# A change to a kernel

A Trainium2 kernel in Tile. Each change is traced through the code before it is run; then its result is given, and at the end why.

## The inputs

The reference program's inputs, by name, type and shape:

~~~text
x: float32 [16, 112, 256]
ctx_1024: float32 [16, 375, 256]
mask_BxS2_bf1: bool [16, 375]
mask_1x1xSxS2_ik1: int32 [1, 1, 112, 375]
g_xattn: float32 [4]
g_ffn: float32 [4]
L0_xattn_wq: float32 [256, 256]
L0_xattn_bq: float32 [256]
L0_xattn_wk: float32 [256, 256]
L0_xattn_bk: float32 [256]
L0_xattn_wv: float32 [256, 256]
L0_xattn_bv: float32 [256]
L0_xattn_ln_g: float32 [256]
L0_xattn_ln_b: float32 [256]
L0_xattn_kan_base_w: float32 [256, 256]
L0_xattn_kan_spline_w: float32 [256, 256, 8]
L0_xattn_kan_spline_scaler: float32 [256, 256]
L0_ffn_Wq: float32 [256, 256]
L0_ffn_routers: float32 [255, 256]
L0_ffn_leaf_keys: float32 [256, 256]
L0_ffn_leaf_values: float32 [256, 256]
L0_ffn_Wout_w: float32 [256, 256]
L0_ffn_Wout_b: float32 [256]
L1_xattn_Wq: float32 [1024, 256]
L1_xattn_Wkv: float32 [2048, 256]
L1_xattn_Wout: float32 [256, 1024]
L1_xattn_b_out: float32 [256]
L1_ffn_w1: float32 [8, 256, 128]
L1_ffn_b1: float32 [8, 128]
L1_ffn_w2: float32 [8, 128, 256]
L1_ffn_b2: float32 [8, 256]
L1_ffn_centroids: float32 [8, 256]
L1_ffn_w_route: float32 [8, 256]
L2_xattn_Wq: float32 [256, 256]
L2_xattn_bq: float32 [256]
L2_xattn_Wk: float32 [256, 256]
L2_xattn_bk: float32 [256]
L2_xattn_Wv: float32 [256, 256]
L2_xattn_bv: float32 [256]
L2_xattn_Wo: float32 [256, 256]
L2_xattn_bo: float32 [256]
L2_ffn_ln_w: float32 [256]
L2_ffn_Wg: float32 [256, 8]
L2_ffn_bg: float32 [8]
L2_ffn_W1a: float32 [8, 256, 1024]
L2_ffn_b1a: float32 [8, 1024]
L2_ffn_W1b: float32 [8, 256, 1024]
L2_ffn_b1b: float32 [8, 1024]
L2_ffn_W2: float32 [8, 1024, 256]
L2_ffn_b2: float32 [8, 256]
L3_xattn_Wq: float32 [256, 256]
L3_xattn_bq: float32 [256]
L3_xattn_Wk: float32 [256, 256]
L3_xattn_bk: float32 [256]
L3_xattn_Wv: float32 [256, 256]
L3_xattn_bv: float32 [256]
L3_xattn_Wo: float32 [256, 256]
L3_xattn_bo: float32 [256]
L3_ffn_w1: float32 [8, 704, 256]
L3_ffn_w2: float32 [8, 256, 704]
L3_ffn_w3: float32 [8, 704, 256]
L3_ffn_new_w1: float32 [1, 704, 256]
L3_ffn_new_w2: float32 [1, 256, 704]
L3_ffn_new_w3: float32 [1, 704, 256]
L3_ffn_gate_weight: float32 [8, 256]
L3_ffn_new_gate_weight: float32 [1, 256]
L3_ffn_gate_bias: float32 [1]
~~~

## The kernel

This version passes the check below. Parts that the changes do not touch are left out, as marked.

~~~python
from contextlib import ExitStack
import numpy as np
import concourse.bacc as bacc
import concourse.bass as bass
import concourse.tile as tile
from concourse import mybir
from concourse._compat import with_exitstack
from concourse.bass_utils import run_bass_kernel_spmd
from concourse.masks import make_identity, make_upper_triangular
F32 = mybir.dt.float32
U8 = mybir.dt.uint8
BF16 = mybir.dt.bfloat16
# ... lines 13 to 16 left out
PSUM = bass.MemoryType.PSUM
P = 128
NB, S, KV, D = 16, 112, 375, 256
KC = 125
T = NB * S
NT = T // P
HT = NT // 2
GT = 4 * S
# ... lines 25 to 36 left out
_COLS = {}
def _col_layout():
    at = 0
# ... lines 40 to 47 left out
NCOL = _col_layout()
_ROWS = {}
def _row_layout():
    at = 0
# ... lines 52 to 58 left out
NROW = _row_layout()
C_M8, C_M9, C_KT, C_COS, C_SIN = 0, 64, 145, 520, 632
C_CEN = 744
NCON = 752
@with_exitstack
def flamingo_kernel(ctx, tc, a, out):
    nc = tc.nc
    const = ctx.enter_context(tc.tile_pool(name="const", bufs=1))
# ... lines 67 to 69 left out
    filler, fill_pairs = [], False
    psum = None
    def banks(tag):
        return tc.tile_pool(name=f"{tag}ps", bufs=2, space=PSUM)
# ... lines 74 to 88 left out
        return psum.tile([P, 512], F32, tag="mm", name=name, bufs=1)
# ... lines 90 to 93 left out
    rows = const.tile([P, NROW], F32, name="rows")
    nc.scalar.dma_start(rows, a["rows"].partition_broadcast(P))
    cols = const.tile([P, NCOL], F32, name="cols")
# ... lines 97 to 109 left out
        at, n = _COLS[name]
        return cols[:, at + i:at + i + 1]
    def cmat(name, k, n):
        at, _ = _COLS[name]
        return cols[:, at + k * n:at + (k + 1) * n]
    def row(name, parts=P):
        at, n = _ROWS[name]
# ... lines 117 to 126 left out
    lnp = ctx.enter_context(tc.tile_pool(name="lnp", bufs=3))
# ... lines 128 to 137 left out
    def free(inst):
# ... lines 139 to 184 left out
    def norm_rows(n, bank, tr=None, act=True, scale_by=None, keep=None, h=None):
# ... lines 186 to 188 left out
        tp = bank(f"tp{n}")
        if len(tp.shape) == 2:
            tp = tp[:, :D].rearrange("p (c t) -> p c t", c=2)
        for c in range(2):
            (tr or nc.tensor.transpose)(tp[:, c, :], h[:, c * P:(c + 1) * P], ident)
        if scale_by is not None:
            for c in range(2):
                nc.scalar.activation(
                    hT[:, c, n * P:(n + 1) * P], tp[:, c, :], AF.Identity,
                    scale=col(scale_by, c),
# ... lines 199 to 206 left out
    def mm2(dst, lhs, rhs, mm=None):
        for k in range(2):
            (mm or nc.tensor.matmul)(dst, lhs(k), rhs(k), start=(k == 0), stop=(k == 1))
    def spin(dst, n, src=None, mm=None):
        for _ in range(n):
            (mm or nc.tensor.matmul)(
                dst, ident, rows[:, :dst.shape[1]] if src is None else src, start=True, stop=True
            )
    def gated_add(pool, n, ps, g, bias):
        src = ps
        if bias is not None:
            t = pool.tile([P, D], F32, tag="oadd", name=f"oadd{n}", bufs=2)
            nc.vector.tensor_tensor(t, ps, bias, ALU.add)
            src = t
        nc.vector.scalar_tensor_tensor(x[:, n, :], src, g, x[:, n, :], ALU.mult, ALU.add)
    first_cb = const.tile([P, 2, KV], F32, name="first_cb")
    def context(pool, tag, b, bufs=2):
        if b == 0 and tag in ("a0", "a1"):
            if tag == "a0":
                nc.sync.dma_start(first_cb, cv[:, :, :KV])
            return first_cb
        cb = pool.tile([P, 2, KV], F32, tag="cb", name=f"{tag}cb{b}", bufs=bufs)
        nc.sync.dma_start(cb, cv[:, :, b * KV:(b + 1) * KV])
        return cb
# ... lines 231 to 291 left out
    def attention8(pool, pp, tag, hd, nu, qb, wq, wk, wv, q_out, k_out, unit_done,
                   mask_of=None, beside=(), divide=True, on_act=False, by_act=(0, 1), first=None, extra=None, calm=None):
# ... lines 294 to 296 left out
        units = NB * nu
        made = {}
        def bank(name):
            return pp.tile([P, 512], F32, tag="fm", name=f"{tag}{name}", bufs=3)
        pin = tc.keep_in_program_order
        def mm(*args, **kw):
            pin(nc.tensor.matmul(*args, **kw))
        def tr(*args):
# ... lines 305 to 307 left out
        def both(dst, lhs, rhs):
            for k in range(2):
                mm(dst, lhs(k), rhs(k), start=(k == 0), stop=(k == 1))
        def kv_tasks(w):
            b, un = divmod(w, nu)
            def k_part(c, act):
                if c == 0:
                    if un == 0:
                        made["cb", b] = context(pool, tag, b)
                    made["kT", w] = pool.tile(
                        [P, nc_, KV], F32, tag="kT", name=f"{tag}kT{w}", bufs=2
                    )
                ps = bank(f"kps{w}_{c}")
                both(ps[:, :KV], lambda k: wk(k, un * nc_ + c), lambda k: made["cb", b][:, k, :])
                pin(k_out(made["kT", w][:, c, :], ps[:, :KV], c, act))
            def v_part(i, act):
                if i == 0:
                    made["v", w] = pool.tile([KC, 3, W], F32, tag="v", name=f"{tag}v{w}", bufs=3)
                ps = bank(f"vps{w}_{i}")
                both(ps[:KC, :W], lambda k: made["cb", b][:, k, i * KC:(i + 1) * KC],
                     lambda k: wv(k, un))
# ... lines 329 to 331 left out
        def q_tasks(G):
            n = qb * S
            def q_part(c, act):
                if c == 0:
                    made["qT", G] = pool.tile(
                        [P, nu * nc_, n], F32, tag="qT", name=f"{tag}qT{G}", bufs=2
                    )
                ps = bank(f"qps{G}_{c}")
                both(ps[:, :n], lambda k: wq(k, c), lambda k: hT[:, k, G * n:(G + 1) * n])
                pin(q_out(made["qT", G][:, c, :], ps[:, :n], c, G, act))
# ... lines 342 to 345 left out
        def scores(w, half):
            b, un = divmod(w, nu)
            if mask_of is not None and un == 0 and half == 0:
                made["nm"] = mask_of(b)
# ... lines 350 to 352 left out
            pe = pool.tile([S, 4, KV], F32, tag="pe", name=f"{tag}pe{w}_{half}", bufs=2)
            made["pe", w, half] = pe
            for p in range(2):
                sc = pp.tile([P, 2, 512], F32, tag="sc", name=f"{tag}sc{w}_{half}{p}", bufs=2)
                made["sc", p] = sc
                for j in range(2):
                    c, p0 = where(4 * half + 2 * p + j)
                    mm(sc[:S, j, :KV], made["qT", b // qb][p0:p0 + hd, un * nc_ + c, qs],
                       made["kT", w][p0:p0 + hd, c, :], start=True, stop=True)
            for p in range(2):
                sc = made["sc", p]
                mx = pool.tile([S, 2], F32, tag="mx", name=f"{tag}mx{w}_{half}{p}", bufs=3)
                made["mx", p] = mx
                if mask_of is None:
                    pin(nc.vector.tensor_reduce(mx, sc[:S, :, :KV], AX.X, ALU.max, negate=True))
                else:
                    for j in range(2):
                        pin(nc.vector.tensor_tensor_reduce(
                            pe[:, 2 * p + j, :], sc[:S, j, :KV], made["nm"], 1.0, FMAX, ALU.add,
                            ALU.min, mx[:, j:j + 1],
                        ))
        def exponentials(w, half, p):
            pe, sc, mx = made["pe", w, half], made["sc", p], made["mx", p]
            sums = made["sums", w][:, 4 * half + 2 * p:4 * half + 2 * p + 2]
            for j in range(2):
                e = pe[:, 2 * p + j, :]
                pin(nc.scalar.activation(
                    e, sc[:S, j, :KV] if mask_of is None else e, AF.Exp, bias=mx[:, j:j + 1],
# ... lines 381 to 389 left out
        def by_keys(w, half, p):
            pe = made["pe", w, half]
            if p == 0:
                made["pT", w, half] = pool.tile(
                    [KC, 4, 3 * S], F32, tag="pT", name=f"{tag}pT{w}_{half}", bufs=2
                )
            pT = made["pT", w, half]
            for h in (2 * p, 2 * p + 1):
                tp = bank(f"tp{w}_{half}{h}")
                for i in range(3):
                    tr(tp[:KC, i * S:(i + 1) * S], pe[:, h, i * KC:(i + 1) * KC], ident[:S, :S])
                copy(pT[:, h, :], tp[:KC, :3 * S], h in by_act)
        def values(w, half):
            if half == 0:
                made["po", w] = pp.tile([P, 512], F32, tag="po", name=f"{tag}po{w}", bufs=1)
            po, pT, v = made["po", w], made["pT", w, half], made["v", w]
            side = min(hc, 4)
            for h0 in range(0, 4, side):
                for i in range(3):
                    for h in range(h0, h0 + side):
                        hu = 4 * half + h
                        c, p0 = where(hu)
                        mm(po[p0:p0 + hd, c * S:(c + 1) * S], v[:, i, hu * hd:(hu + 1) * hd],
                           pT[:, h, i * S:(i + 1) * S], start=i == 0, stop=i == 2)
            if half == 1:
                b, un = divmod(w, nu)
                return unit_done(b, un, po, made["sums", w], bank, mm, tr)
# ... lines 417 to 419 left out
        for t in (first(bank, tr) if first else []) + q_tasks(0):
            t(False)
        beside = list(beside)
        late, asked = [], []
        steps = [(w, half) for w in range(units) for half in range(2)]
        group = nu * qb
        for s in range(len(steps) + 1):
            if s < len(steps):
                w, half = steps[s]
                if half == 0:
                    if w % group == 0 and w + group < units:
                        asked = q_tasks(w // group + 1)
                    n = -(-nu * nc_ // group)
                    if extra:
                        late += extra(w, bank, tr)
                    late += asked[:n]
                    asked = asked[n:]
                    if w + 1 < units:
# ... lines 438 to 458 left out
            for t in beside[:2]:
                t()
            beside = beside[2:]
            if calm:
                calm.pop(0)()
# ... lines 464 to 467 left out
    def to_slots(dst, src, second=nc.sync):
        for h in range(8):
            p0 = 32 * (h % 4)
            pin = free if second is nc.sync else pinned
            pin((second if h % 2 else nc.sync).dma_start(dst[p0:p0 + 16, h // 4::2, :], src[16 * h:16 * h + 16, :, :]))
    half_on = [(r // 16) * 16 + (r + 8) % 16 for r in range(32)]
    def rotary_parts(pool, tag, dst, src, cos, sin, sign, pin=free):
        rot = []
        def shuffle():
            rot.append(pool.tile(list(src.shape), F32, tag="rot", name=f"rot{tag}", bufs=1))
            pin(nc.vector.stream_shuffle(rot[0], src, half_on))
        return [
            shuffle,
            lambda: pin(nc.vector.scalar_tensor_tensor(
                rot[0], rot[0], sign, sin, ALU.mult, ALU.mult)),
            lambda: pin(nc.vector.scalar_tensor_tensor(dst, src, sign, cos, ALU.mult, ALU.mult)),
            lambda: pin(nc.vector.tensor_tensor(dst, dst, rot[0], ALU.add)),
        ]
    def kv_store(tag):
        k = dram.tile([NB, P, 2, KV], F32, name=f"{tag}ks")
        v = dram.tile([NB, KC, 3, 512], F32, name=f"{tag}vs")
        return k, v
# ... lines 490 to 517 stand in the diff
                    held["kp"] = ps_pair(f"{tag}kps{b}")
                ps = held["kp"][:, c, :]
            else:
                ps = ps_pt(f"{tag}kps{b}_{c}")
            kc = held["kc"]
# ... lines 523 to 529 stand in the diff
                    held["vp"] = ps_pair(f"{tag}vps{b}")
                ps = held["vp"][:, i0 // 2, :]
            else:
                ps = (ps_o if n == 2 else ps_mm)(f"{tag}vps{b}_{i0}")
            for i in range(n):
                mm2(ps[:KC, i * D:(i + 1) * D],
                    lambda k: held["cb"][:, k, (i0 + i) * KC:(i0 + i + 1) * KC], wv)
            vt = vts[b % 2]
            nc.scalar.copy(
                vt[:, i0:i0 + n, :, :16],
# ... lines 540 to 546 stand in the diff
                     lambda b=b: v_part(b, 0, 2), lambda b=b: v_part(b, 2, 1)]
        return todo
    empty = const.tile([P, D], F32, name="empty")
    nc.vector.memset(empty, 0.0)
    def query_slots(pool, tag):
        return pool.tile([P, 4, T], F32, name=f"{tag}qT", bufs=1)
    def zero_slots(qT, G):
        pinned(nc.vector.memset(qT[:, :, G * GT:(G + 1) * GT], 0.0))
    def k_tiles(pool, tag):
        return [pool.tile([P, 4, KV], F32, name=f"{tag}kT{i}", bufs=1) for i in range(3)]
    def v_tiles(pool, tag):
        return [pool.tile([KC, 3, 512], F32, name=f"{tag}v{i}", bufs=1) for i in range(3)]
    def load_k(kTs, store, b):
        to_slots(kTs[b % 3], store[0][b])
    def load_v(vs_, store, b):
        pinned(nc.sync.dma_start(vs_[b % 3], store[1][b]))
    def first_keys(kTs, store):
        for t in kTs:
            pinned(nc.vector.memset(t, 1.0))
        for b in range(2):
            load_k(kTs, store, b)
    def query_group(pool, tag, qT, wq, q_out, G, ps=None, mm=None, later=None):
        qc = pool.tile([P, 2, GT], F32, tag="qc", name=f"{tag}qc{G}", bufs=2)
        if ps is None:
            ps = ps_pair(f"{tag}qps{G}")
        for c in range(2):
            mm2(ps[:, c, :GT], lambda k: wq(k, c), lambda k: hT[:, k, G * GT:(G + 1) * GT], mm)
        todo = list(q_out(qc, ps, G) or ())
        todo.append(lambda: to_slots(
            qT[:, :, G * GT:(G + 1) * GT], qc, nc.sync if mm else nc.scalar))
# ... lines 577 to 581 left out
    def moments_at(*at):
        return lambda *_: moments(*at, pinned)
    def roots_at(*at):
        return lambda *_: roots(*at, pinned)
    hs = {}
    def scaled_at(n):
        return lambda *_: hs.update({n + i: scaled(n + i, pinned) for i in range(2)})
    def rows_at(n, m=2, scale_by=None):
        def task(room, three, mm, tr):
            ps = room()
            for i in range(m):
                norm_rows(n + i, lambda _: ps[:, 2 * i:2 * i + 2, :], tr, scale_by=scale_by,
                          h=hs.pop(n + i))
        return task
    both = const.tile([P, NT, 16], F32, name="both")
    class Outcome:
        def __init__(self, wo, g, rms, scale_by, w, E, bias, store, with_x):
            self.wo, self.g, self.rms, self.scale_by = wo, g, rms, scale_by
            self.w, self.E, self.bias, self.store, self.with_x = w, E, bias, store, with_x
        def add(self, n, ps, mm=None, pin=free):
            for i in range(2):
                for c in range(2):
                    mm2(ps[:, 2 * i + c, :], lambda k: hT[:, k, (n + i) * P:(n + i + 1) * P],
                        lambda k: self.wo[:, k, c * P:(c + 1) * P], mm)
            xs = x[:, n:n + 2, :].rearrange("p i (c d) -> p (i c) d", c=2)
            pin(nc.vector.scalar_tensor_tensor(xs, ps, self.g, xs, ALU.mult, ALU.add))
        def scale(self, i, pin=free):
            hs[i] = scaled(i, pin)
            nc.sync.dma_start(self.store[0][i * P:(i + 1) * P, :], hs[i])
            if self.with_x:
                nc.sync.dma_start(self.store[1][i * P:(i + 1) * P, :], x[:, i, :])
        def route(self, n, ps, mm=None, pin=free):
            E = self.E
            for i in range(2):
                for k in range(2):
                    (mm or nc.tensor.matmul)(
                        ps[:, 16 * i:16 * i + E], hT[:, k, (n + i) * P:(n + i + 1) * P],
                        self.w(k), start=k == 0, stop=k == 1,
                    )
            pin(nc.vector.tensor_tensor(
# ... lines 622 to 643 stand in the diff
            self.parts[i]()
        def rest(self, tag, bias):
            n = NT - 2
            ps = ps_pair(f"{tag}ops").rearrange("p i (j d) -> p (i j) d", d=P)[:, 2:6, :]
            self.add(n, ps)
            bias[n // 2]()
            moments(n, 2)
            roots(n, 2, rms=self.rms)
            for i in range(n, n + 2):
# ... lines 653 to 661 stand in the diff
            for t in ts:
                nc.vector.memset(t, fill)
            return ts
        mxs = fixed([S, 4, 32], "mx", 3, 0.0)
        mi = pp.tile([P, 512], F32, name=f"{tag}mi", bufs=1)
        M_MX, M_PO, M_OD, M_OT, M_END = 0, S, 2 * S, 2 * S + P, 3 * S + P
        tiles = {}
        def mm(*args, **kw):
            tc.keep_in_program_order(nc.tensor.matmul(*args, **kw))
        def tr(*args):
            tc.keep_in_program_order(nc.tensor.transpose(*args))
        def cols_of(b):
            return slice(b * S, (b + 1) * S)
        def scores(u):
            b, gr = divmod(u, 4)
            kT, mx = kTs[b % 3], mxs[u % 3]
            sc = tiles["sc"] = pp.tile([P, 4, 512], F32, tag="sS", name=f"{tag}sc{u}", bufs=1)
            for j in range(4):
                p0 = 32 * j
                mm(sc[:S, j, :KV], qT[p0:p0 + 32, gr, cols_of(b)], kT[p0:p0 + 32, gr, :],
                   start=True, stop=True)
            for j in range(spins[0] if u < 6 else 0):
                spin(sc[:, j % 4, KV + 1:KV + 1 + P], 1, None, mm)
            if nm is None:
                pinned(nc.vector.tensor_reduce(mx[:, :, 16], sc[:S, :, :KV], AX.X, ALU.min))
            else:
                for j in range(4):
                    ms = pool.tile([S, KV], F32, tag="ms", name=f"{tag}ms{u}_{j}", bufs=2)
                    pinned(nc.vector.tensor_tensor_reduce(
                        ms, sc[:S, j, :KV], nm, 1.0, FMAX, ALU.add, ALU.min, mx[:, j, 16:17]
                    ))
        def maxima(u):
            b, gr = divmod(u, 4)
            tr(mi[:, M_MX:M_MX + S], mxs[u % 3].rearrange("p h r -> p (h r)"), ident[:S, :S])
            qa = pool.tile([P, S], F32, tag="qa", name=f"{tag}qa{u}", bufs=3)
            nc.vector.tensor_tensor(
                qa, mi[:, M_MX:M_MX + S], qT[:, gr, cols_of(b)], ALU.subtract
            )
            tiles["qa", u] = qa
        def by_keys(r):
            heads = range(3 * r, min(3 * r + 3, 4 * units))
            n = len(heads)
            st = pp.tile([P, 3, 512], F32, tag="sT", name=f"{tag}st{r}", bufs=1)
            if maskT is not None:
                for i in range(n):
                    mm(st[:KC, i, :3 * S], ident_b[:KC, :KC], maskT, start=True, stop=False)
            for c in range(3):
                for i, h in enumerate(heads):
                    kT, qa, p0 = kTs[h // 16 % 3], tiles["qa", h // 4], 32 * (h % 4)
                    mm(st[:KC, i, c * S:(c + 1) * S],
                       kT[p0:p0 + 32, h // 4 % 4, c * KC:(c + 1) * KC], qa[p0:p0 + 32, :],
                       start=maskT is None, stop=maskT is None or c == 2)
            pT = pool.tile([KC, 3, 3 * S], F32, tag="pT", name=f"{tag}pT{r}", bufs=4)
            nc.scalar.activation(pT[:, :n, :], st[:KC, :n, :3 * S], AF.Exp)
            tiles["pT", r] = pT
        def values(u):
            v = vs_[u // 4 % 3]
            for c in range(3):
                for h in range(4 * u, 4 * u + 4):
                    p0, hb = 32 * (h % 4), h % 16
                    mm(mi[p0:p0 + 32, M_PO:M_PO + S], v[:, c, 32 * hb:32 * hb + 32],
                       tiles["pT", h // 3][:, h % 3, c * S:(c + 1) * S],
# ... lines 724 to 726 left out
            tiles["od", u] = od
        def by_queries(u):
            tr(mi[:S, M_OD:M_OD + P], tiles["od", u], ident)
        def normalise(u):
# ... lines 731 to 733 left out
            if u % 2 == 0:
                tiles["o", u // 2] = pool.tile([S, P], F32, tag="o", name=f"{tag}o{u}", bufs=2)
            o = tiles["o", u // 2][:, u % 2 * 64:u % 2 * 64 + 64]
# ... lines 737 to 739 left out
            )
        def by_rows(w):
            b, c = divmod(w, 2)
            tr(mi[:, M_OT:M_OT + S], tiles["o", w], ident[:S, :S])
            nc.scalar.copy(oT[:, c, cols_of(b)], mi[:, M_OT:M_OT + S])
        rounds = {}
        for r in range(-(-4 * units // 3)):
            k, i = divmod(r, 4)
            rounds[3 * k + (2, 3, 4, 4)[i], (1, 1, 0, 1)[i]] = r
        if spins[1]:
            sc = pp.tile([P, 4, 512], F32, tag="sS", name=f"{tag}spin", bufs=1)
            spin(sc[:, 0, :], spins[1], None, mm)
        for s in range(units + 6):
# ... lines 753 to 776 stand in the diff
                t()
            if s % 4 == 2 and b + 2 < NB:
                load_k(kTs, store, b + 2)
            if s % 4 == 3 and b + 2 < NB:
                if b == 0:
                    pinned(nc.vector.memset(vs_[2][:, 0, :1], 0.0))
                load_v(vs_, store, b + 2)
    def outcome_bias(pool, tag, wo, bv_at, bias, g):
        bvc = pool.tile([P, 2], F32, name=f"{tag}bvc", bufs=1)
        nc.sync.dma_start(bvc, a["rows"][bv_at:bv_at + D].rearrange("(c p) -> p c", p=P))
        ps = ps_mm(f"{tag}bias")
        mm2(ps[:, :D], lambda k: bvc[:, k:k + 1].to_broadcast([P, P]), lambda k: wo[:, k, :])
        brow = pool.tile([P, D], F32, name=f"{tag}brow", bufs=1)
        nc.vector.tensor_tensor(brow, ps[:, :D], row(bias), ALU.add)
# ... lines 791 to 819 left out
    def row_store(tag):
        rs = dram.tile([T + P, D], F32, name=f"{tag}rows")
# ... lines 822 to 825 left out
    def dispatch(pool, keep, tag, one, two, gates, n_e):
# ... lines 827 to 847 left out
        if not filler:
# ... lines 849 to 916 left out
        if filler:
            fill(len(filler))
# ... lines 919 to 937 left out
    def expert_blocks(
        pool, keep, tag, n_e, weights, chunks, biased, ei, tok, gs, dst, scale_by=None, hooks=None,
    ):
        rs, acc = dst
        nf = len(chunks)
        def block(b):
            e = nc.values_load(
                ei[0:1, b:b + 1], engines=[mybir.EngineType.SP], min_val=0, max_val=n_e - 1,
                skip_runtime_bounds_check_because="clamped to n_e - 1; a count is not negative",
            )
            wa, wb, w2, bias = weights(e, b)
# ... lines 949 to 963 left out
            for c in range(2):
                src = tp[:, c * BK:(c + 1) * BK]
                if scale_by is None:
                    nc.vector.tensor_copy(xT[:, c, :], src)
                else:
                    nc.vector.tensor_scalar(xT[:, c, :], src, col(scale_by, c), None, ALU.mult)
            hid = pool.tile([P, nf, BK], F32, tag="hid", name=f"{tag}hid{b}", bufs=2)
            for f2 in range(0, nf, 2):
                ab = ps_pair(f"{tag}ab{b}_{f2}")
# ... lines 973 to 977 left out
                for f in range(f2, min(f2 + 2, nf)):
                    fn = chunks[f][1]
                    pa, pb = (ab[:fn, f - f2, j * BK:(j + 1) * BK] for j in range(2))
                    s = pool.tile([P, BK], F32, tag="gs", name=f"{tag}gs{b}_{f}", bufs=3)
                    if biased:
                        nc.scalar.activation(s[:fn], pa, AF.Silu, bias=bias(0, f))
                        nc.vector.scalar_tensor_tensor(
                            hid[:fn, f, :], pb, bias(1, f), s[:fn], ALU.add, ALU.mult
# ... lines 986 to 991 left out
            for i in range(2):
                for f, (f0, fn) in enumerate(chunks):
# ... lines 994 to 1001 left out
            for t in (hooks or {}).get(b, ()):
# ... lines 1003 to 1025 left out
    with tc.tile_pool(name="yT", bufs=1) as yTp:
        yT = yTp.tile([P, 2, T], F32, name="yT")
        wq, wk, wv, wbase = (w3(w_l0, i * 512, D) for i in range(4))
        with tc.tile_pool(name="l0x", bufs=2) as pool:
            bqv = pool.tile([P, 2], F32, name="bqv", bufs=1)
            at = _ROWS["bv0"][0]
            nc.scalar.dma_start(bqv, a["rows"][at:at + D].rearrange("(c p) -> p c", p=P))
            nc.vector.tensor_tensor(
                bqv, bqv, cols[:, _COLS["bq0"][0]:_COLS["bq0"][0] + 2], ALU.add
# ... lines 1035 to 1037 left out
            y = pool.tile([S, NB, D], F32, name="y", bufs=1)
            ready, calm, made0 = [], [], []
            ymv = pool.tile([S, NB, 2], F32, name="ymv", bufs=1)
            yrs = pool.tile([S, NB], F32, name="yrs", bufs=1)
            def q_out0(dst, ps, c, G, act):
                if c == 0:
                    res[G] = pool.tile([P, 2, GT], F32, tag="res", name=f"res{G}", bufs=2)
                tc.keep_in_program_order(
                    nc.scalar.activation(res[G][:, c, :], ps, AF.Identity, bias=bqv[:, c:c + 1])
# ... lines 1047 to 1050 left out
            def k_out0(dst, ps, c, act):
                if act:
                    return nc.scalar.activation(dst, ps, AF.Identity, bias=col("bk0", c))
                return nc.vector.tensor_scalar(dst, ps, col("bk0", c), None, ALU.add)
            def unit_done0(b, un, po, sums, bank, mm, tr):
                made0[:] = bank, tr
# ... lines 1057 to 1059 left out
                def by_queries(act):
                    ps = bank(f"yps{b}")
                    for i, src in enumerate((yo, res[b // 4][:, :, qs])):
                        for c in range(2):
                            at = i * D + c * P
                            tr(ps[:S, at:at + P], src[:, c, :], ident)
# ... lines 1066 to 1073 left out
                    calm.append(lambda: stats_of_y(b))
                    for f, last in ends.items():
                        if last == b:
                            at = slice(f, b + 1)
                            calm.append(lambda: inv_sqrt(
# ... lines 1079 to 1095 left out
            def turned_y(b):
                bank, tr = made0
# ... lines 1098 to 1107 left out
            behind = [(4, 5, 6), (7, 8), (9, 10), (11, 12), (13,)]
# ... lines 1109 to 1111 left out
            with tc.tile_pool(name="a0ps", bufs=1, space=PSUM) as pp:
                attention8(
# ... lines 1114 to 1116 left out
                    first=lambda bank, tr: norm0(-1, bank, tr), extra=norm0, calm=calm,
# ... lines 1118 to 1130 left out
        kv_at = kv_stage.enter_context(tc.tile_pool(name="kv2", bufs=2, side="right"))
# ... lines 1132 to 1144 left out
        with tc.tile_pool(name="kan", bufs=2) as pool:
            two_col = pool.tile([P, 1], F32, name="two_col", bufs=1)
            nc.vector.memset(two_col, 2.0)
            for t0 in range(0, T, 256):
# ... lines 1149 to 1160 left out
                for j in range(8):
                    u = pool.tile([P, 512], F32, tag="u", name=f"u{t0}_{j}", bufs=3)
                    nc.scalar.activation(
                        u.rearrange("p (c t) -> p c t", c=2), yb, AF.Abs,
                        bias=con[:, C_CEN + j:C_CEN + j + 1], scale=2.5,
                    )
                    ab = pool.tile([P, 2, 512], F32, tag="ab", name=f"ab{t0}_{j}", bufs=3)
                    nc.vector.tensor_scalar(ab[:, 1, :], u, -1.0, 0.0, ALU.add, ALU.min)
                    nc.scalar.activation(ab[:, 0, :], u, AF.Relu, bias=two_col, scale=-1.0)
                    sq = pool.tile([P, 2, 512], F32, tag="sq", name=f"sq{t0}_{j}", bufs=2)
                    nc.scalar.activation(sq, ab, AF.Square)
                    nc.vector.tensor_tensor(ab, ab, sq, ALU.mult)
                    sp = pool.tile([P, 2, 256], F32, tag="sp", name=f"sp{t0}_{j}", bufs=3)
                    nc.vector.scalar_tensor_tensor(
                        sp.rearrange("p c t -> p (c t)"), ab[:, 1, :], 4.0, ab[:, 0, :],
                        ALU.mult, ALU.add,
                    )
                    add_terms(sp, lambda c: w_sp[c][:, j * D:(j + 1) * D], False, j == 7)
# ... lines 1179 to 1193 left out
    nc.sync.dma_start(first_cb, cv[:, :, :KV])
    w_l1x = [load_w(n) for n in ("w_l1q", "w_l1k", "w_l1v", "w_l1o")]
    with tc.tile_pool(name="l0f", bufs=1) as pool:
        for half in range(2):
            qT = pool.tile([P, 2, HT * P], F32, tag="qT", name=f"fq{half}")
            gl = pool.tile([P, HT, 2 * P], F32, tag="gl", name=f"gl{half}")
            gr = pool.tile([P, HT, 2 * P], F32, tag="gr", name=f"gr{half}")
            for s0 in range(0, HT * P, GT):
                for c in range(2):
                    ps = ps_mm(f"fqp{half}_{s0}_{c}")
# ... lines 1204 to 1206 left out
                    nc.vector.tensor_copy(qT[:, c, s0:s0 + GT], ps[:, :GT])
            for n in range(HT):
                ps = ps_pt(f"fg{half}_{n}")
                mm2(ps[:, :255], lambda k: qT[:, k, n * P:(n + 1) * P], lambda k: wr[:, k, :255])
# ... lines 1211 to 1216 left out
            lp = [
                pool.tile([P, HT, 2 * P], F32, tag=f"lp{i}", name=f"lp{half}_{i}") for i in range(2)
# ... lines 1219 to 1232 left out
            for c in range(2):
                for n0 in range(0, HT, 4):
                    m = min(4, HT - n0)
                    tp = ps_pt(f"ltp{half}_{c}_{n0}")
# ... lines 1237 to 1242 left out
            for s0 in range(0, HT * P, GT):
                for c in range(2):
                    ps = ps_mm(f"frp{half}_{s0}_{c}")
# ... lines 1246 to 1248 left out
            for n in range(HT):
                ps = ps_pt(f"fop{half}_{n}")
# ... lines 1251 to 1256 left out
    fill(len(filler))
# ... lines 1258 to 1271 left out
    def route1(n, bank, mm=nc.tensor.matmul):
        ps = bank(f"r1_{n}")
        for k in range(2):
            mm(ps[:, :16], hT[:, k, n * P:(n + 1) * P], wr1[:, k, :], start=k == 0, stop=k == 1)
        nc.vector.tensor_copy(both[:, n, :], ps[:, :16])
    stage.close()
    with tc.tile_pool(name="l1x", bufs=2) as pool, tc.tile_pool(
        name="a1ps", bufs=1, space=PSUM
    ) as pp:
        wq, wk, wv = (w.rearrange("p (k n) -> p k n", k=2) for w in w_l1x[:3])
        wo = w_l1x[3].rearrange("p (k n) -> p k n", k=8)
        def mask1(b):
            mu = pool.tile([S, KV], U8, tag="mu", name=f"mu{b}", bufs=2)
            nc.sync.dma_start(mu, a["mask1"][b].partition_broadcast(S))
            nm = pool.tile([S, KV], F32, tag="nm", name=f"nm{b}", bufs=2)
            nc.vector.tensor_scalar(nm, mu, -FMAX, FMAX, ALU.mult, ALU.add)
            return nm
        def q_out1(dst, ps, c, G, act):
# ... lines 1290 to 1296 left out
        def key_rotations(pool):
            tabs = pool.tile([P, 2, KV], F32, name="tabs", bufs=1)
            for h in range(8):
                for i in range(2):
                    nc.gpsimd.dma_start(
                        tabs[16 * h:16 * h + 16, i, :],
                        a["con"][16 * i:16 * i + 16, C_KT:C_KT + KV],
                    )
            held = {}
            def start(b, c):
                held[b, c] = pool.tile([P, KV], F32, tag="kraw", name=f"kraw{b}_{c}", bufs=3)
                nc.gpsimd.dma_start(held[b, c], store_kv2[0][b, :, c, :])
            def turn(b, c):
                k = held[b, c]
                for part in rotary_parts(
                        pool, f"k{b}_{c}", k, k, tabs[:, 0, :], tabs[:, 1, :], 1.0, pinned):
                    part()
                nc.gpsimd.dma_start(kr_store[b, :, c, :], k)
            todo, halves = [], [(b, c) for b in range(NB) for c in range(2)]
            for h in halves[:2]:
                start(*h)
            for i, h in enumerate(halves):
                ahead = halves[i + 2:i + 3]
                parts = [(n, i // 3) for n in all3][i % 3:i % 3 + 1] if i < 27 else []
                todo += [lambda ahead=ahead: [start(*n) for n in ahead],
# ... lines 1322 to 1324 left out
        def norm1(n, bank, tr):
            if n in (7, 11):
                norm_stats(n, 4 if n == 7 else 3)
            norm_rows(n, bank, tr)
        oT1, added, turned = {}, [], []
        def unit_done1(b, un, po, sums, bank, mm, tr):
# ... lines 1331 to 1341 left out
            def tile_of(n, act):
                ps = bank(f"ops{n}")
                for k in range(8):
                    mm(ps[:, :D], oT1[n][:, k, :], wo[:, k, :], start=k == 0, stop=k == 7)
# ... lines 1346 to 1348 left out
            if un == 1:
                todo += [lambda act, n=n: normed(n, 1, bank, tr) for n in added]
                todo += [lambda act, n=n: route1(n, bank, mm) for n in turned]
# ... lines 1352 to 1354 left out
        attention8(
            pool, pp, "a1", 64, 2, 2, lambda k, c: wq[:, k, c * P:(c + 1) * P],
            lambda k, c: wk[:, k, c * P:(c + 1) * P],
            lambda k, un: wv[:, k, un * 512:(un + 1) * 512],
            q_out1, k_out1, unit_done1, mask1, key_rotations(pool), on_act=True,
            extra=lambda w, bank, tr: [
                lambda act: norm1(HT + w - 1, bank, tr)] if 1 <= w <= HT else [],
# ... lines 1362 to 1374 left out
    q_at = q_stage.enter_context(tc.tile_pool(name="l2q", bufs=1, side="right"))
# ... lines 1376 to 1382 left out
    def q_out2(qc, ps, G):
        for c in range(2):
            nc.scalar.activation(
                qc[:, c, :], ps[:, c, :GT], AF.Identity, bias=b2x[:, 0, c:c + 1]
# ... lines 1387 to 1391 left out
        for c in range(2):
            four = qc[:, c, :].rearrange("p (b t) -> p b t", b=4)
            parts += rotary_parts(
                q_at, f"q{G}_{c}", four, four, cos, sin, -1.0, pinned if G > 1 else free
            )
        return parts
    def queries2(G, *args):
        query_group(
            q_at, "a2", a2qT, lambda k, c: wqs[:, k, c * P:(c + 1) * P], q_out2, G, *args
        )
    with tc.tile_pool(name="l1f", bufs=2) as pool:
# ... lines 1403 to 1416 left out
        for e, t0, tn in [(e, *b) for e in range(late) for b in BLOCKS] + [
                (e, *b) for b in BLOCKS for e in range(late, E1)]:
            ps = ps_mm(f"e1h{e}_{t0}") if (t0 // 512 + e) % 2 else ps_o(f"e1h{e}_{t0}")
            mm2(ps[:, :tn], lambda k: w1[:, e, k, :], lambda k: hT[:, k, t0:t0 + tn])
            hid = pool.tile([P, 512], F32, tag="hid", name=f"e1d{e}_{t0}", bufs=3)
            nc.scalar.activation(hid[:, :tn], ps[:, :tn], AF.Gelu, bias=col("b1", e))
            for i in range(tn // P):
                n = t0 // P + i
                po = ps_pt(f"e1o{e}_{n}")
# ... lines 1426 to 1429 left out
            for _ in range(2 if e else 1):
                if gated:
                    gated.pop(0)()
            if t0 + tn == T and e < late:
# ... lines 1434 to 1437 left out
                if e == 1:
                    prepare = outcome_bias(
# ... lines 1440 to 1444 left out
                queries2(t0 // 512 - 1)
    outcome2 = Outcome(
        w3(w_l2o, 0, D), g_x(2), True, "lnw", lambda k: cmat("wg", k, E2), E2, row("bg"), store2,
        False,
    )
    with tc.tile_pool(name="l2x", bufs=2) as pool:
        turns = {2: [], 3: []}
        def group2(G):
            return lambda room, three, mm, tr: queries2(G, three(), mm, turns[G])
        def later_tiles():
            at = {s: [moments_at(8 + s, 1)] for s in range(6)}
            for first, n, m in ((4, 8, 4), (8, 12, 2)):
                parts = root_parts(n, m, pinned)
# ... lines 1458 to 1484 stand in the diff
            lg = both[:, :, :E2]
            one, two = chosen(pool, lg, E2)
            gates = softmax_of(pool, lg, two, E2, g_f(2), keep)
            ei, tok, gs = dispatch(pool, keep, "d2", one, two, gates, E2)
        fill(len(filler))
        kv_stage.close()
        q_at = q_stage.enter_context(tc.tile_pool(name="l3q", bufs=1, side="right"))
        wq3s = q_at.tile([P, 2, D], F32, name="wq3s", bufs=1)
        def load_wq3(k):
            for odd in range(2):
                at = 512 * k + D * odd
                nc.sync.dma_start(
# ... lines 1497 to 1507 left out
        maskT = q_at.tile([KC, 3 * S], BF16, name="maskT", bufs=1)
        some = q_at.tile([P, S], F32, name="some", bufs=1)
        def prepare3():
            first_keys(a3k, store_kv3)
            at = _COLS["bqP"][0]
            nc.vector.tensor_tensor(bqs, cols[:, at:at + 2], cols[:, at + 2:at + 4], ALU.add)
# ... lines 1514 to 1521 left out
            nc.vector.tensor_scalar(maskT, ps[:KC, :3 * S], -MASKED, None, ALU.mult)
# ... lines 1523 to 1531 left out
        b_src = a["cols"][:, b_at:b_at + 128].rearrange("p (j e f) -> p j e f", j=2, e=E2)
        def weights2(e, b):
            ts = []
            for tag, n in (("wa", "w_l2e1a"), ("wb", "w_l2e1b"), ("wc", "w_l2e2")):
                w = wslot(f"{tag}2_{b}")
                nc.sync.dma_start(w, a[n][bass.ds(e, 1)].rearrange("o p n -> (o p) n"))
                ts.append(w)
            bias = biases.tile([P, 2, 1, 8], F32, tag="bias", name=f"bias2_{b}")
            nc.sync.dma_start(bias, b_src[:, :, bass.ds(e, 1), :])
            wa, wb = (t.rearrange("p (k n) -> p k n", k=2) for t in ts[:2])
            w2_ = ts[2].rearrange("p (f n) -> p f n", f=8)
            return wa, wb, w2_, lambda j, f: bias[:, j, 0, f:f + 1]
        with tc.tile_pool(name="l2f", bufs=2) as pool:
            biases = pool
            prepare = []
# ... lines 1547 to 1551 left out
            expert_blocks(
                pool, keep, "b2", E2, weights2, [(f * P, P) for f in range(8)], True, ei, tok, gs,
                store2, "lnw", {
                    0: [sums_begin], 3: [lambda: prepare.extend(prepare3())],
                    **{4 + G: [lambda G=G: zero_slots(a3qT, G)] for G in range(4)},
# ... lines 1557 to 1564 left out
    outcome3 = Outcome(
        wo3, g_x(3), False, None, lambda k: cmat("wgate", k, E3), E3, row("bgate"), store3, True,
    )
    with tc.tile_pool(name="l3x", bufs=2) as pool:
        a3v = v_tiles(pool, "a3")
        def q_out3(qc, ps, G):
# ... lines 1571 to 1576 left out
                ))
        def queries3(G, *args):
            query_group(
                pool, "a3", a3qT, lambda k, c: wq3s[:, k, c * P:(c + 1) * P], q_out3, G, *args
            )
        def group3(G):
            return lambda room, three, mm, tr: queries3(G, three(), mm)
        spin(ps_pair("spin3")[:, 0, :], 12)
        for n in (0, 2):
            normed(n, 2, ps_pt, by_act=True)
        queries3(0)
        for b in range(2):
            load_v(a3v, store_kv3, b)
# ... lines 1590 to 1603 stand in the diff
    psum = stage.enter_context(banks("l3f"))
    with tc.tile_pool(name="l3k", bufs=1) as keep:
        with tc.tile_pool(name="l3r", bufs=2) as pool:
            outcome3.rest("a3", prepare)
            spin(ps_mm("spin4")[:, :256], 10, hT[:, 1, T - 256:])
            sg = pool.tile([P, NT, E3], F32, name="sg", bufs=1)
            nc.vector.tensor_scalar(sg, both[:, :, :E3], -88.0, None, ALU.max)
            nc.scalar.activation(sg, sg, AF.Exp, scale=-1.0)
            nc.vector.tensor_scalar(sg, sg, 1.0, None, ALU.add)
            nc.vector.reciprocal(sg, sg)
            one, two = chosen(pool, sg, E3)
            nc.vector.tensor_tensor(sg, sg, two, ALU.mult)
            tmp = pool.tile([P, NT], F32, name="gsum", bufs=1)
            normalised(sg, tmp, E3, g_f(3), 1e-20)
            ei, tok, gs = dispatch(pool, keep, "d3", one, two, sg, E3)
        def weights3(e, b):
            ts = []
            for n in ("w1", "w3"):
                w = wslot(f"{n}_{b}")[:, :2 * HID]
                nc.sync.dma_start(w, all3[n][bass.ds(e, 1)].rearrange("o p n -> (o p) n"))
                ts.append(w.rearrange("p (k n) -> p k n", k=2))
# ... lines 1625 to 1629 left out
        with tc.tile_pool(name="l3f", bufs=2) as pool:
# ... lines 1631 to 1657 left out
def _constants():
    con = np.zeros((P, NCON), np.float32)
    for at, n in ((C_M8, 8), (C_M9, 9)):
# ... lines 1661 to 1663 left out
    ang = np.arange(KV, dtype=np.float32)[:, None] * inv[None, :]
# ... lines 1665 to 1667 left out
    con[:, C_KT:C_KT + KV] = np.tile(np.concatenate([cos, sin]), (4, 1))
# ... lines 1669 to 1671 left out
def _lay_out(i):
    g = {k: np.asarray(v) for k, v in i.items()}
    c = _rows_in_chunks
    out = {
        "x": g["x"].reshape(T, D),
        "ctxT": g["ctx_1024"].reshape(NB * KV, D).T,
        "mask1": g["mask_BxS2_bf1"].view(np.uint8),
        "mask3": g["mask_1x1xSxS2_ik1"].reshape(S, KV),
        "con": _constants(),
    }
    out["w_l0"] = np.concatenate(
        [c(g["L0_xattn_" + n].T) for n in ("wq", "wk", "wv", "kan_base_w")], axis=1
# ... lines 1684 to 1698 left out
    wq, wk = g["L2_xattn_Wq"].T, g["L2_xattn_Wk"].T
    bq, bk = g["L2_xattn_bq"], g["L2_xattn_bk"]
# ... lines 1701 to 1703 left out
    out["w_l2b"] = np.concatenate(
        [c(_in_slots(wk, wk[:, rot])), c(g["L2_xattn_Wv"].T), c(g["L2_xattn_Wo"].T)], axis=1
# ... lines 1706 to 1719 left out
    cols = {
# ... lines 1721 to 1724 left out
        "bkC": _columns(_in_slots(bk, bk[rot])),
# ... lines 1726 to 1730 left out
    out["cols"] = np.concatenate([cols[n] for n in _COLS], axis=1)
    rows = {
# ... lines 1733 to 1738 left out
    out["rows"] = np.concatenate([rows[n] for n in _ROWS])
# ... lines 1740 to 1743 left out
def kernel(**inputs):
    nc = bacc.Bacc("TRN2", target_bir_lowering=False, num_devices=1)
    arrays, args = {}, {}
    for name, v in _lay_out(inputs).items():
        arrays[f"in_{name}"] = v
        args[name] = nc.dram_tensor(
# ... lines 1750 to 1755 left out
    return r.results[0]["out_0"].reshape(NB, S, D)
~~~

## The check

Each version is built for the chip and then run in the instruction-level simulator with its race detector on. The run must end, and the outputs must be finite and agree with the reference within bounds. A version can fail by a data race, a semaphore race, a deadlock, NaN or inf, wrong values, a read of memory that it has not written, or a refusal by the build. The simulator fills memory that was never written with NaN and refuses most reads of bytes that still belong to an earlier tile. Tile gives a tile its slot at its first write; tiles of one tag take their slots in the order in which the code first writes them, while other ready work may be reordered; a deadlock over slots is found when the kernel is built. The race detector takes semaphore waits and drains, with what follows from them, as order. Queue order serves between TensorE's matmuls and transposes, except in the row-tile case below; on another engine it does not order a compute instruction's write after an earlier compute instruction's read, whatever the distance. It also counts as data races, when nothing orders them, two engines on one PSUM bank and 32-partition quadrant, reads included; two matmuls from different row tiles of one tiling mode into one bank and quadrant; and two Pool instructions in which different Q7 cores both read or both write the same 16 partitions, the cores being counted from each operand's start partition. A wait on an engine's compute instruction covers its earlier compute instructions. Most reads of SBUF or PSUM bytes last written under another tensor's name are refused, padding included.

## Change 1, to the kernel above

~~~diff
--- before.py
+++ after.py
@@ -490,28 +490,30 @@
     store_kv2, store_kv3 = kv_store("a2"), kv_store("a3")
     kr_store = dram.tile([NB, P, 2, KV], F32, name="krs")
     NB3 = 6
-    def keys_and_values3(pool, tag, batches):
+    def keys_and_values3(pool, tag, batches, ahead=0):
         wkv = pool.tile([P, 1024], F32, name=f"{tag}w", bufs=1)
         nc.sync.dma_start(wkv, a["w_l3"][:, 1024:])
         wk, wv = (w3(wkv, i * 512, D) for i in range(2))
         at = _COLS["bk3"][0]
         return keys_and_values(
             pool, tag, lambda k, c: wk[:, k, c * P:(c + 1) * P], lambda k: wv[:, k, :],
-            cols[:, at:at + 2], store_kv3, batches,
+            cols[:, at:at + 2], store_kv3, batches, ahead,
         )
     def fill(n=1):
         for _ in range(n):
             if filler:
                 filler.pop(0)()
-    def keys_and_values(pool, tag, wk, wv, bk, store, batches):
+    def keys_and_values(pool, tag, wk, wv, bk, store, batches, ahead=0):
         ks, vs = store
         vts = [pool.tile([KC, 3, 16, 32], F32, name=f"{tag}v{i}", bufs=1) for i in range(2)]
         for t in vts:
             nc.gpsimd.memset(t, 1.0)
         held = {}
+        store_queue = nc.scalar if ahead else nc.sync
+        cbs = [context(pool, tag, b, ahead) for b in batches] if ahead else []
         def k_part(b, c):
             if c == 0:
-                held["cb"] = context(pool, tag, b, 3)
+                held["cb"] = cbs.pop(0) if ahead else context(pool, tag, b, 3)
                 held["kc"] = pool.tile([P, 2, KV], F32, tag="kc", name=f"{tag}kc{b}", bufs=2)
             if fill_pairs:
                 if c == 0:
@@ -523,7 +525,7 @@
             mm2(ps[:, :KV], lambda k: wk(k, c), lambda k: held["cb"][:, k, :])
             nc.scalar.activation(kc[:, c, :], ps[:, :KV], AF.Identity, bias=bk[:, c:c + 1])
             if c == 1:
-                nc.sync.dma_start(ks[b], kc)
+                store_queue.dma_start(ks[b], kc)
         def v_part(b, i0, n):
             if fill_pairs:
                 if i0 == 0:
@@ -540,7 +542,7 @@
                 ps[:KC, :n * D].rearrange("p (i h e) -> p i h e", i=n, h=16),
             )
             if i0:
-                nc.sync.dma_start(vs[b], vt.rearrange("p i h e -> p i (h e)"))
+                store_queue.dma_start(vs[b], vt.rearrange("p i h e -> p i (h e)"))
         todo = []
         for b in batches:
             todo += [lambda b=b: k_part(b, 0), lambda b=b: k_part(b, 1),
@@ -622,22 +624,22 @@
                 both[:, n:n + 2, :E], ps[:, :32].rearrange("p (i e) -> p i e", i=2)[:, :, :E],
                 self.bias.unsqueeze(1).to_broadcast([P, 2, E]), ALU.add,
             ))
-        def tasks(self, between, behind, bias):
-            for n, at in zip(range(0, NT - 2, 2), (23, 31, 39, 47, 55, 63)):
-                last = at == 63
-                between.setdefault(at, []).append(
+        def tasks(self, at, to, behind, bias):
+            for n, at_n in zip(range(0, NT - 2, 2), at):
+                add_at, rows, route_at = at_n
+                to.setdefault(add_at, []).append(
                     lambda room, three, mm, tr, n=n: self.add(n, room(), mm, pinned))
                 todo = [bias[n // 2], moments_at(n, 1), moments_at(n + 1, 1)]
                 todo += [lambda n=n, i=i: self.part(n, i, pinned) for i in range(4)]
                 todo += [lambda n=n + i: self.scale(n, pinned) for i in range(2)]
                 for i, t in enumerate(todo):
-                    behind.setdefault(64 + i // 3 if last else at + 1 + i, []).append(t)
-                for i in range(2):
-                    between.setdefault(at + (4 if last else 10) + i, []).append(
-                        rows_at(n + i, 1, self.scale_by))
-                between.setdefault(at + (6 if last else 13), []).append(
+                    s = add_at + 1 + min(i, 7)
+                    behind.setdefault(min(s, 64 + i // 3), []).append(t)
+                for i, s in enumerate(rows):
+                    m = 2 // len(rows)
+                    to.setdefault(s, []).append(rows_at(n + i, m, self.scale_by))
+                to.setdefault(route_at, []).append(
                     lambda room, three, mm, tr, n=n: self.route(n, room()[:, 2, :], mm, pinned))
-            return between, behind
         def part(self, n, i, pin):
             if i == 0:
                 self.parts = root_parts(n, 2, pin, self.rms)
@@ -653,9 +655,9 @@
                 self.scale(i)
                 norm_rows(i, ps_pt, scale_by=self.scale_by, h=hs.pop(i))
             self.route(n, ps_o(f"{tag}r"))
-    def attention16(pool, pp, tag, qT, kTs, vs_, store, nm=None, maskT=None, tasks=({}, {}), spins=(0, 0)):
+    def attention16(pool, pp, tag, qT, kTs, vs_, store, nm=None, maskT=None, tasks=({}, {}, {}), spins=(0, 0)):
         units = 4 * NB
-        between, behind = tasks
+        between, amid, behind = tasks
         oT = hT
         def fixed(shape, name, n, fill):
             ts = [pool.tile(shape, F32, name=f"{tag}{name}{i}", bufs=1) for i in range(n)]
@@ -753,24 +755,40 @@
             b = s // 4
             if s < units:
                 scores(s)
-            def room():
-                if s >= units:
-                    tiles["sc"] = pp.tile([P, 4, 512], F32, tag="sS", name=f"{tag}sp{s}", bufs=1)
-                return tiles["sc"][:, :, KV + 1:KV + 1 + P]
+            def three():
+                return pp.tile([P, 3, 512], F32, tag="sT", name=f"{tag}bt{s}_{len(tiles)}", bufs=1)
+            def free_bank():
+                if "free" not in tiles:
+                    tiles["free"] = pp.tile([P, 4, 512], F32, tag="sS", name=f"{tag}fr", bufs=1)
+                    tiles["next"] = 0
+                tiles["next"] += 1
+                return tiles["free"][:, tiles["next"] % 4, :].rearrange("p (c t) -> p c t", c=4)
+            def bank():
+                return free_bank() if s >= units else three()[:, 0, :].rearrange(
+                    "p (c t) -> p c t", c=4)
+            def beside():
+                return free_bank() if s >= units else tiles["sc"][:, :, KV + 1:KV + 1 + P]
+            def amidst():
+                for t in amid.get(s, ()):
+                    t(beside, three, mm, tr)
             for t in between.get(s, ()):
-                t(room, lambda: pp.tile([P, 3, 512], F32, tag="sT", name=f"{tag}bt{s}", bufs=1), mm, tr)
+                t(bank, three, mm, tr)
             if (s, 0) in rounds:
                 by_keys(rounds[s, 0])
             if 4 <= s < units + 4:
                 values(s - 4)
+            if (s, 0) in rounds:
+                amidst()
             if (s, 1) in rounds:
                 by_keys(rounds[s, 1])
+            if (s, 0) not in rounds:
+                amidst()
+            if s >= 6 and s % 2 == 0:
+                by_rows(s // 2 - 3)
             if 4 <= s < units + 4:
                 by_queries(s - 4)
             if 1 <= s < units + 1:
                 maxima(s - 1)
-            if s >= 6 and s % 2 == 0:
-                by_rows(s // 2 - 3)
             if 4 <= s < units + 4:
                 normalise(s - 4)
             for t in behind.get(s, ()):
@@ -1458,27 +1476,28 @@
                 for i in range(4):
                     at.setdefault(first + i, []).append(parts[i])
             for n in range(8, 14):
-                at.setdefault(min(n, 12), []).append(
+                at.setdefault(n + (n - 8) // 2, []).append(
                     lambda n=n: hs.update({n: scaled(n, pinned)}))
-            for G, first in ((2, 14), (3, 22)):
+            for G, first in ((2, 15), (3, 23)):
                 for i in range(9):
                     at.setdefault(first + min(i, 7), []).append(lambda G=G: turns[G].pop(0)())
             return at
         stage.close()
+        amid, behind = {10: [rows_at(8)], 13: [rows_at(10)], 16: [rows_at(12)]}, later_tiles()
+        outcome2.tasks(
+            ((22, (34,), 37), (31, (43,), 46), (40, (52,), 64), (49, (58,), 64),
+             (55, (64,), 65), (61, (67,), 69)),
+            amid, behind, prepare)
         with tc.tile_pool(name="a2ps", bufs=1, space=PSUM) as pp:
             attention16(
                 pool, pp, "a2", a2qT, a2k, a2v, store_2,
-                tasks=outcome2.tasks(
-                    {9: [rows_at(8, 1)], 10: [rows_at(9, 1)], 11: [rows_at(10, 1)],
-                     12: [rows_at(11, 1)], 13: [rows_at(12, 1)], 14: [group2(2), rows_at(13, 1)],
-                     17: [group2(3)]},
-                    later_tiles(), prepare),
+                tasks=({14: [group2(2)], 17: [group2(3)]}, amid, behind),
                 spins=(6, 0),
             )
     q_stage.close()
     psum = stage.enter_context(banks("l2f"))
     kv_at = kv_stage.enter_context(tc.tile_pool(name="kv3", bufs=2, side="right"))
-    filler += keys_and_values3(kv_at, "k3b", range(NB3, NB))
+    filler += keys_and_values3(kv_at, "k3b", range(NB3, NB), NB - NB3)
     with tc.tile_pool(name="l2k", bufs=1) as keep:
         with tc.tile_pool(name="l2r", bufs=2) as pool:
             outcome2.rest("a2", prepare)
@@ -1590,14 +1609,19 @@
         moments(4, NT - 4, pinned)
         roots(4, NT - 4, pinned)
         stage.close()
+        between = {
+            2: [rows_at(4)], 3: [rows_at(6)], 5: [group3(1)], 6: [rows_at(8)],
+            8: [rows_at(10)], 9: [group3(2)], 11: [rows_at(12)], 12: [group3(3)],
+        }
+        behind = {s: [scaled_at(n)] for s, n in ((1, 4), (2, 6), (5, 8), (7, 10), (10, 12))}
+        outcome3.tasks(
+            ((18, (29, 30), 32), (27, (38, 39), 41), (36, (47, 48), 50), (45, (56, 57), 59),
+             (54, (65, 66), 68), (63, (67, 68), 69)),
+            between, behind, prepare)
         with tc.tile_pool(name="a3ps", bufs=1, space=PSUM) as pp:
             attention16(
                 pool, pp, "a3", a3qT, a3k, a3v, store_kv3, off, maskT,
-                outcome3.tasks({
-                    2: [rows_at(4)], 3: [rows_at(6)], 5: [group3(1)], 6: [rows_at(8)],
-                    8: [rows_at(10)], 9: [group3(2)], 11: [rows_at(12)], 12: [group3(3)],
-                }, {s: [scaled_at(n)] for s, n in ((1, 4), (2, 6), (5, 8), (7, 10), (10, 12))},
-                prepare),
+                (between, {}, behind),
                 spins=(8, 5),
             )
     q_stage.close()
~~~

### Trace

**1. Hunks in order.**
- H1: `keys_and_values3` passes on a new `ahead`.
- H2: `keys_and_values` with `ahead` loads every context tile up front (tag `cb`, `bufs=ahead`) and picks `store_queue`.
- H3, H4: the `ks[b]` and `vs[b]` stores use `store_queue`.
- H5: `Outcome.tasks` takes explicit steps for add, rows and route, and places `todo` into `behind` by a new formula.
- H6: `attention16` takes `between, amid, behind`.
- H7: `room` is replaced by `three` (tag `sT`), `free_bank` (tag `sS`), `bank`, `beside` and `amidst`. `by_rows` moves ahead of `by_queries` and `maxima` (bank `mi`, `oT = hT`).
- H8: a2 gets new steps for `scaled`, `turns`, rows and outcome.
- H9: k3b gets `ahead = NB - NB3`.
- H10: a3 gets new outcome steps, all in `between`.

**2. H2–H4, H9.** `ahead` = 10, batches 6..15, so ten `cb` tiles sit in ten slots and no slot is waited for. Each takes 2·375·4 = 3000 bytes per partition, 30000 against 9000 before. The SBUF total cannot be formed, since several pools are left out, so a refusal for space stays possible. A plain fp32 store from the scalar queue is legal, and the passing shapes are kept.

**3. When are hT columns final?** `values(u)` and `normalise(u)` run at s = u+4. `by_rows(w)` runs at s = 2w+6 and needs unit 2w+1, normalised at 2w+5, so the earlier position in the step is still after it. Batch b is complete in `oT` at s = 4b+8.
- Pair n=0 reads tokens up to 255, batch 2, ready at 16. n=2: batch 4, 24. n=4: batch 6, 32. n=6: batch 9, 44. n=8: batch 11, 52. n=10: token 1535, batch 13, 60.
- a2 adds at 22, 31, 40, 49, 55, 61. a3 adds at 18, 27, 36, 45, 54, 63. Each comes after its ready step.

**4. Early rows.** In a2, `rows_at(8)` at 10, `rows_at(10)` at 13 and `rows_at(12)` at 16 write tokens 1024..1791. `group2(2)` at 14 reads tokens 896..1343 (tiles 7..10) and `group2(3)` at 17 reads tiles 10..13. Both follow their writers. `by_rows` reaches token 896 only at s = 38.
- `scaled(n)` is at n+(n−8)//2: 8, 9, 11, 12, 14, 15, each before its `hs.pop`. Root parts finish at 7 and 11, appended ahead of `scaled` in the same step.
- `turns[2]` pops at 15..22 after 14, `turns[3]` at 23..30. Batch 8 scores at 32 and batch 12 at 48, so the queries are ready.

**5. `behind` formula.** Item i goes to min(add+1+min(i,7), 64+i//3).
- a2, add 22: items at 23..30, both scales at 30, rows at 34, route at 37. Pairs 31, 40, 49 scale at 39, 48, 57, with rows at 43, 52, 58.
- Add 55: items at 56..63, rows at 64, route at 65.
- Add 61: items at 62, 63, 64, 65, 65, 65, 66, 66, 66, rows at 67, route at 69. The order is monotone.
- `self.parts` is shared: pair 8 uses it at 59..62, pair 10 resets it at 65. Pair 6 used it at 53..56, clear of 59.
- a3, add 54: scales at 62, rows at 65 and 66. Add 63: items at 64..66, rows at 67 and 68. Pair 8 parts run 58..61, pair 10 from 65.
- Between 66 and 67 in a3, `hs` holds 8 and 9 at 62, 8 is popped at 65 and 9 at 66 before `behind[66]` adds 10 and 11. At most two are live, as before. The tag of `scaled` is left out.

**6. `beside` for s < 64 (a2).** It returns `sc[:, :, 376:504]`, [P,4,128], the old `room`. `rows_at` with m=2 uses `ps[:, 0:2]` and `ps[:, 2:4]`, three-dimensional, which `norm_rows` takes as is. For outcome rows, `m = 2 // 1 = 2` and i = 0, which gives `rows_at(n, 2)`. The accesses share the `sc` tile with the `tensor_reduce`, and Tile tracks banks within one tile. `route` uses `room()[:, 2, :]`, 128 columns with 32 needed.

**7. `free_bank` for s ≥ 64.** One `sS` tile is allocated, after the last use of `sc63`: a2 has no amid task at 63, and `maxima(63)` reads `mxs`, not `sc`.
- a2: amid[64] holds route 4, route 6, rows 8 on banks 1, 2, 3. Then route 8 at 65 takes bank 0, rows 10 at 67 bank 1, route 10 at 69 bank 2.
- Each view is [P,4,128] within one bank. Reuse of bank 1 is a write after a VectorE read inside the same tile, which Tile orders.
- In `rows_at` all four transposes and the evacuations share one bank. They are single non-accumulating writes, and the reads of tile n and writes of tile n+1 are same-tile, same-bank pairs of two engines that Tile serialises.
- Step 69 exists, since the loop runs `range(units + 6)`. It has no (s,0) round, so `amidst()` fires on the second test. Exactly one of the two tests holds at every s.

**8. `bank` for s < 64 (a3).** `three()[:, 0, :]` takes a fresh `sT` tile with `bufs=1`. The previous `st` is released by its `Exp`, issued earlier, so no cycle forms.
- `add` writes four groups of 128 columns into one bank, each `mm2` with start then stop, pinned in order. The Trainium skill, "PSUM — Partial Sum Buffer", says a starting matmul clears the bank's written-bits but leaves data, so finished groups survive and no two are open together. The `scalar_tensor_tensor` reads all 512 written columns with one PSUM input.
- `route` does the same with two sequential groups, and the read slices `[:, :, :E]`, the written columns.
- Row tiles: `by_keys` writes `st` banks with 32-row matmuls, and the new tile's writers wait for slot release, so those are complete. The next `st` waits on the readers of the `bt` tile.
- Names: `bt{s}_{len(tiles)}` could repeat only for two calls in one step. a3 steps 2..12, adds, rows and routes below 64 are all distinct. Step 68 has two tasks (route 8, rows 11), both on `free_bank`. Route 8 follows rows 8 and 9, route 10 at 69 follows rows 11 at 68.
- a3 rows 4..13 at 2..11 precede `by_rows` on their columns: token 512 is batch 4, written from s = 22.

**9. Moved `by_rows`.** It writes `mi[:, 352:464]` and ScalarE copies it out. `by_queries` and `maxima` then write other columns of the same bank and tile, which Tile serialises against the copy. `tiles["o"]` has two slots: o(w) is read at 2w+6 and o(w+2) is first written at 2w+8. The `values` group in `mi` closes within its own call, before `amidst` or any transpose.

**10. Rows overwriting hT.** Outcome rows for pair n rewrite hT tokens only after `add` has read them, and `by_rows` is past those tokens by step 3. Late routes 4 and 6 at 64 read tokens 512..1023, which nothing rewrites after 52 and 58. `rest` handles tiles 12 and 13 after the loop.

**11. Weighing.** No printed line gives a certain fault. The riskiest new access is the `add` into a single `sT` bank in a3, closed by the sequential `start=(k == 0), stop=(k == 1)` in `mm2` and the `bufs=1` slot wait. The remaining risk is the 21000 extra bytes of `cb`, which cannot be summed. The forecast is a pass.

Verdict before the run: it passes the check (chance of passing: 66 in 100).

### Result

The version passed the check. It also gave the right result on a Trainium2 chip.

## Why change 1 passed

A near version deadlocked:

~~~text
DeadlockException: Deadlock detected!
Tile h13_12108 (needed by I-12109, InstTensorScalarPtr from kernel.py::181) is waiting for a slot of tag 'h' of pool 'lnp' (bufs=3); all of that tag's slots are held by h10_12009, h11_12061, h12_12106.
If the tiles on a line above must be live at the same time, raise bufs= for their tag or give some of them another tag.
  line 1777, in kernel: with tile.TileContext(nc) as tc:
~~~

From that version to this one:

~~~diff
--- before.py
+++ after.py
@@ -1477,5 +1477,5 @@
                     at.setdefault(first + i, []).append(parts[i])
             for n in range(8, 14):
-                at.setdefault(min(n, 12), []).append(
+                at.setdefault(n + (n - 8) // 2, []).append(
                     lambda n=n: hs.update({n: scaled(n, pinned)}))
             for G, first in ((2, 15), (3, 23)):
~~~

The tightest place is the `h` tiles that `scaled` makes in a2. The message gives the limit: tag 'h' of pool 'lnp', `bufs=3`. Tile's rule is that a slot is taken at a tile's first write and freed only after its last use, read or write. The body of `scaled` is left out.

The change regrouped the readers into pairs: `amid = {10: [rows_at(8)], 13: [rows_at(10)], 16: [rows_at(12)]}`. The line `at.setdefault(n + (n - 8) // 2, [])` puts `scaled` at steps 8, 9, 11, 12, 14, 15. Each pair is consumed before the next begins, so at most two are held.

The near version kept `min(n, 12)`, giving steps 8, 9, 10, 11, 12, 12. Tiles 10, 11 and 12 fill the three slots and tile 13 asks for a fourth at step 12, as the message lists. The first reader that could free one is `rows_at(10)` at step 13. The cycle likely closes there: its transposes write banks of `sc` that the pinned `tensor_reduce` of `scores(13)` reads first, and that reduce is pinned behind the blocked `h13_12108`.

`min(n, 12)` also stood in the original kernel, protected by single readers `rows_at(n, 1)` at steps 9 to 14, which kept at most two live. A larger `bufs` is not run.

The trace in hindsight. Step 4 reached the deciding line and listed "8, 9, 11, 12, 14, 15", but tested only that each comes after its root parts and before its `hs.pop`, tests that `min(n, 12)` also meets. It did not count live `h` tiles against `bufs=3`. Step 5 made that count only for the end of a3, and step 11 named a different access as the riskiest.

Steps resting on left-out lines include 5 (the tag of `scaled`), 7 (the evacuations in `norm_rows`), 9 (the start and stop flags in `values`). The build settles step 2's doubt over the 21000 extra bytes, and the clean run settles steps 7 to 9 for the race detector.

To carry over. When a change delays or regroups the readers of tiles from a shared tag in a pinned step schedule, count the tiles live at every step against that tag's `bufs`. Checking that each write precedes its read is not enough.
